# A change to a kernel

A Trainium2 kernel in raw Bass. Each change is traced through the code before it is run; then its result is given, and at the end why.

## The reference

~~~python
import numpy as np
import jax
import jax.numpy as jnp
def _softmax(x, axis=-1):
    return jax.nn.softmax(x, axis=axis)
def _gelu(x):
    return jax.nn.gelu(x, approximate=True)
def _silu(x):
    return jax.nn.silu(x)
def _sigmoid(x):
    return jax.nn.sigmoid(x)
def _layernorm(x, axis=-1, eps=1e-05):
    m = jnp.mean(x, axis=axis, keepdims=True)
    v = jnp.var(x, axis=axis, keepdims=True)
    return (x - m) / jnp.sqrt(v + eps)
def _scatter_add(tgt, idx, src, axis=0):
    return tgt.at[idx].add(src)
def _segment_sum(src, seg, n):
    return jax.ops.segment_sum(src, seg, n)
kernel_name = 'mk_adaln_d1_jaxref_r8_7c9596'
def setup_inputs(seed: int=0):
    np.random.seed(seed)
    _w = jnp.asarray
    def _L0_attn_setup():
        import jax, jax.numpy as jnp
        import numpy as np
        D_MODEL = 128
        N_HEADS = 16
        D_HEAD = D_MODEL // N_HEADS
        B, T = (2, 256)
        EPS = 1e-05
        key = jax.random.key(seed)
        ks = jax.random.split(key, 5)
        s = 1.0 / np.sqrt(D_MODEL)
        return {'x': jax.random.normal(ks[0], (B, T, D_MODEL), dtype=jnp.float32), 'W_q': jax.random.normal(ks[1], (D_MODEL, D_MODEL), dtype=jnp.float32) * s, 'W_k': jax.random.normal(ks[2], (D_MODEL, D_MODEL), dtype=jnp.float32) * s, 'W_v': jax.random.normal(ks[3], (D_MODEL, D_MODEL), dtype=jnp.float32) * s, 'W_o': jax.random.normal(ks[4], (D_MODEL, D_MODEL), dtype=jnp.float32) * s, 'gn_weight': jnp.ones((D_MODEL,), dtype=jnp.float32), 'gn_bias': jnp.zeros((D_MODEL,), dtype=jnp.float32)}
    _L0_attn_in = _L0_attn_setup()
    def _L0_ffn_setup():
        import jax, jax.numpy as jnp
        import numpy as np
        B, S, H = (8, 128, 128)
        FF = 512
        E = 8
        TOP_K = 2
        LN_EPS = 1e-12
        def _layernorm(x, w, b):
            mu = jnp.mean(x, axis=-1, keepdims=True)
            var = jnp.mean(jnp.square(x - mu), axis=-1, keepdims=True)
            return (x - mu) * jax.lax.rsqrt(var + LN_EPS) * w + b
        key = jax.random.key(seed)
        ks = jax.random.split(key, 8)
        sc_h = 1.0 / np.sqrt(H)
        sc_ff = 1.0 / np.sqrt(FF)
        return {'hidden_states': jax.random.normal(ks[0], (B, S, H), jnp.float32), 'router_w': jax.random.normal(ks[1], (E, H), jnp.float32) * sc_h, 'router_b': jnp.zeros((E,), jnp.float32), 'w1': jax.random.normal(ks[2], (E, FF, H), jnp.float32) * sc_h, 'b1': jax.random.normal(ks[3], (E, FF), jnp.float32) * 0.01, 'w2': jax.random.normal(ks[4], (E, H, FF), jnp.float32) * sc_ff, 'b2': jax.random.normal(ks[5], (E, H), jnp.float32) * 0.01, 'ln_w': jnp.ones((H,), jnp.float32), 'ln_b': jnp.zeros((H,), jnp.float32)}
    _L0_ffn_in = _L0_ffn_setup()
    _L0_c = _w((lambda *s: np.random.randn(*s).astype(np.float32) * 0.05)(4, 128))
    _L0_wmod = _w((lambda *s: np.random.randn(*s).astype(np.float32) * 0.05)(128, 6 * 128) * 128 ** (-0.5))
    _d = {'L0_attn_x': _L0_attn_in['x'], 'L0_attn_W_q': _L0_attn_in['W_q'], 'L0_attn_W_k': _L0_attn_in['W_k'], 'L0_attn_W_v': _L0_attn_in['W_v'], 'L0_attn_W_o': _L0_attn_in['W_o'], 'L0_attn_gn_weight': _L0_attn_in['gn_weight'], 'L0_attn_gn_bias': _L0_attn_in['gn_bias'], 'L0_ffn_router_w': _L0_ffn_in['router_w'], 'L0_ffn_router_b': _L0_ffn_in['router_b'], 'L0_ffn_w1': _L0_ffn_in['w1'], 'L0_ffn_b1': _L0_ffn_in['b1'], 'L0_ffn_w2': _L0_ffn_in['w2'], 'L0_ffn_b2': _L0_ffn_in['b2'], 'L0_ffn_ln_w': _L0_ffn_in['ln_w'], 'L0_ffn_ln_b': _L0_ffn_in['ln_b'], 'L0_c': _L0_c, 'L0_wmod': _L0_wmod}
    _x0 = _d['L0_attn_x']
    _d['L0_attn_x'] = jax.random.normal(jax.random.fold_in(jax.random.key(seed), 1), (4, 1024, 128), dtype=_x0.dtype)
    del _x0
    return _d
def reference(L0_attn_x, L0_attn_W_q, L0_attn_W_k, L0_attn_W_v, L0_attn_W_o, L0_attn_gn_weight, L0_attn_gn_bias, L0_ffn_router_w, L0_ffn_router_b, L0_ffn_w1, L0_ffn_b1, L0_ffn_w2, L0_ffn_b2, L0_ffn_ln_w, L0_ffn_ln_b, L0_c, L0_wmod):
    def _L0_attn_ref(x, W_q, W_k, W_v, W_o, gn_weight, gn_bias):
        import jax, jax.numpy as jnp
        import numpy as np
        D_MODEL = 128
        N_HEADS = 16
        D_HEAD = D_MODEL // N_HEADS
        B, T = (2, 256)
        EPS = 1e-05
        b, t, dm = x.shape
        h, dh = (N_HEADS, D_HEAD)
        gammas = 1.0 - 2.0 ** (-5.0 - jnp.arange(h, dtype=jnp.float32))
        q = (x @ W_q.T).reshape(b, t, h, dh)
        k = (x @ W_k.T).reshape(b, t, h, dh)
        v = (x @ W_v.T).reshape(b, t, h, dh)
        idx = jnp.arange(t)
        diff = idx[:, None] - idx[None, :]
        pow_ = jnp.maximum(diff, 0).astype(jnp.float32)
        decay = jnp.where(diff >= 0, gammas[:, None, None] ** pow_, 0.0)
        scale = jnp.sqrt(jnp.float32(dh))
        attn = jnp.einsum('bihd,bjhd->bhij', q, k) * decay[None] / scale
        y = jnp.einsum('bhij,bjhd->bihd', attn, v)
        mean = y.mean(axis=(1, 3), keepdims=True)
        var = y.var(axis=(1, 3), keepdims=True)
        yn = (y - mean) / jnp.sqrt(var + EPS)
        yn = yn.reshape(b, t, dm) * gn_weight + gn_bias
        return yn @ W_o.T
    def _L0_ffn_ref(hidden_states, router_w, router_b, w1, b1, w2, b2, ln_w, ln_b):
        import jax, jax.numpy as jnp
        import numpy as np
        B, S, H = (8, 128, 128)
        FF = 512
        E = 8
        TOP_K = 2
        LN_EPS = 1e-12
        def _layernorm(x, w, b):
            mu = jnp.mean(x, axis=-1, keepdims=True)
            var = jnp.mean(jnp.square(x - mu), axis=-1, keepdims=True)
            return (x - mu) * jax.lax.rsqrt(var + LN_EPS) * w + b
        b, s, h = hidden_states.shape
        flat = hidden_states.reshape(-1, h)
        logits = flat @ router_w.T + router_b
        topk_vals, topk_idx = jax.lax.top_k(logits, TOP_K)
        topk_w = jax.nn.softmax(topk_vals, axis=-1)
        out = jnp.zeros_like(flat)
        n_exp = w1.shape[0]
        for e in range(n_exp):
            cw = jnp.sum(jnp.where(topk_idx == e, topk_w, 0.0), axis=-1)
            y = jax.nn.gelu(flat @ w1[e].T + b1[e], approximate=False)
            y = y @ w2[e].T + b2[e]
            out = out + y * cw[:, None]
        out = out.reshape(b, s, h) + hidden_states
        return _layernorm(out, ln_w, ln_b)
    x = L0_attn_x
    mod = (_silu(L0_c) @ L0_wmod).reshape(L0_c.shape[0], 6, 1, -1)
    sa, ca, ga, sb, cb, gb = (mod[:, 0], mod[:, 1], mod[:, 2], mod[:, 3], mod[:, 4], mod[:, 5])
    ga = (2 * (ga >= 0) - 1) * jnp.maximum(jnp.abs(ga), 0.25)
    gb = (2 * (gb >= 0) - 1) * jnp.maximum(jnp.abs(gb), 0.25)
    h = _layernorm(x, axis=-1) * (1 + ca) + sa
    x = x + ga * _L0_attn_ref(h, L0_attn_W_q, L0_attn_W_k, L0_attn_W_v, L0_attn_W_o, L0_attn_gn_weight, L0_attn_gn_bias)
    h = _layernorm(x, axis=-1) * (1 + cb) + sb
    x = x + gb * _L0_ffn_ref(h, L0_ffn_router_w, L0_ffn_router_b, L0_ffn_w1, L0_ffn_b1, L0_ffn_w2, L0_ffn_b2, L0_ffn_ln_w, L0_ffn_ln_b)
    return x
_drawn_inputs = setup_inputs
def setup_inputs(seed=0):
    import zlib
    import numpy as np
    out = dict(_drawn_inputs(seed))
    spreads = {'L0_attn_gn_weight': (1.0, 0.2),
     'L0_attn_gn_bias': (0.0, 0.312),
     'L0_ffn_router_b': (0.0, 0.371),
     'L0_ffn_ln_w': (1.0, 0.2),
     'L0_ffn_ln_b': (0.0, 0.359)}
    factors = {'L0_ffn_b1': 49.789, 'L0_ffn_b2': 34.184}
    for name, (base, spread) in spreads.items():
        noise = np.random.default_rng([zlib.crc32(name.encode()), seed]).standard_normal(out[name].shape)
        drawn = base * np.exp(spread * noise) if base else spread * noise
        out[name] = jnp.asarray(drawn.astype(out[name].dtype))
    for name, factor in factors.items():
        out[name] = (out[name] * factor).astype(out[name].dtype)
    return out
~~~

## The kernel

This version passes the check below. Parts that the changes do not touch are left out, as marked.

~~~python
from contextlib import ExitStack
import numpy as np
import concourse.bass as bass
from concourse import mybir
F32 = mybir.dt.float32
I32 = mybir.dt.int32
ACT = mybir.ActivationFunctionType
ALU = mybir.AluOpType
AX = mybir.AxisListType
P = 128
HEADS = 16
DH = P // HEADS
BATCHES = 4
# ... lines 14 to 22 stand in the diff
TOKENS = TILES * P
TOP_K = 2
SLOTS = 256
NS = SLOTS // P
REGION = TOKENS + SLOTS
NOWHERE = 8 * TOKENS
ROW = P + 2
WIDE = 4
RING = 4
STEPS = TOP_K * TOKENS // SLOTS + EXPERTS - 1
ROUNDS = -(-STEPS // RING)
LAST_ROUND = STEPS - RING * (ROUNDS - 1)
EPS = 1e-5
# ... lines 36 to 58 stand in the diff
        "token": np.arange(P)[:, None] + P * np.arange(TILES)[None, :],
        "rank": np.tile(np.arange(EXPERTS, 0, -1.0)[None, :], (P, 1)),
        "decay": decay,
    }
    return {k: np.ascontiguousarray(v, np.float32) for k, v in tables.items()}
def plan_tables():
    e = np.arange(EXPERTS)
    tables = {
        "fill": np.tile(SLOTS * np.arange(TOKENS // SLOTS), EXPERTS),
        "upto": (e[None, :] <= e[:, None]).ravel(),
        "step": np.repeat(np.arange(STEPS), EXPERTS),
        "index": np.arange(STEPS),
        "start": REGION * e,
    }
    return {k: np.ascontiguousarray(v, np.float32) for k, v in tables.items()}
# ... lines 74 to 76 left out
def offsets(widths):
    at, out = 0, {}
    for name, n in widths:
        out[name] = (at, at + n)
        at += n
    return out, at
def build(nc, x, weights, consts, experts, plan, out):
# ... lines 84 to 88 left out
    with ExitStack() as ctx:
        def sb(name, cols, parts=P, dtype=F32):
            return ctx.enter_context(nc.sbuf_tensor(name, [parts, cols], dtype))
# ... lines 92 to 95 left out
        def const(name):
            return CONST[:, const_at[name][0]:const_at[name][1]]
        def wgt(name):
            return WGT[:, weight_at[name][0]:weight_at[name][1]]
        X = sb("X", TILES * P)
        YT = sb("YT", TILES * P)
        ROWS = [sb(f"ROWS_{k}", TILES * ROW) for k in range(TOP_K)]
        stat = sb("stat", TILES * 6)
        ystat = sb("ystat", TILES * 6)
        xstat = sb("xstat", TILES * 6)
        mean1, rstd1 = sb("mean1", TILES), sb("rstd1", TILES)
        mean2, rstd2 = sb("mean2", TILES), sb("rstd2", TILES)
        var = sb("var", TILES)
        half = sb("half", TILES)
        minus_half = sb("minus_half", TILES)
        silu = sb("silu", 3 * BATCHES)
        silu_bc = sb("silu_bc", BATCHES * P)
        shiftT, scaleT = sb("shiftT", TILES), sb("scaleT", TILES)
        MOD = sb("MOD", BATCHES * 4 * P)
        gate = sb("gate", 2 * BATCHES * P)
        WOG = sb("WOG", BATCHES * P)
# ... lines 117 to 119 left out
        h0 = [sb(f"h0_{p}", P) for p in range(2)]
        hT = [sb(f"hT_{p}", P) for p in range(2)]
        QK = [sb(f"QK_{p}", 2 * P) for p in range(2)]
        Qm = [sb(f"Qm_{p}", HEADS * P) for p in range(2)]
# ... lines 124 to 132 stand in the diff
        h2t = [sb(f"h2t_{g}", WIDE * P) for g in range(2)]
        BE = TPB * EXPERTS
        route = sb("route", 4 * BE)
        CHOSEN = sb("CHOSEN", BE)
        CHOSEN_BEFORE = sb("CHOSEN_BEFORE", EXPERTS)
        chosen_sum = sb("chosen_sum", EXPERTS)
        topv = sb("topv", 4 * TPB)
        slotf = sb("slotf", TOP_K * TPB)
        SLOT = sb("SLOT", TOP_K * TILES, dtype=I32)
# ... lines 142 to 147 left out
        IN = [sb(f"IN_{r}", NS * ROW) for r in range(RING)]
        EW = [sb(f"EW_{r}", EXPERT_COLS) for r in range(RING)]
        DEST = [sb(f"DEST_{p}", NS, dtype=I32) for p in range(2)]
        INT = [sb(f"INT_{p}", SLOTS) for p in range(2)]
# ... lines 152 to 158 stand in the diff
        BB, QB, KB, YB = bank[0], bank[1], bank[2], bank[3]
        TB = QB[:, 2 * P:3 * P]
        SC = bank[4:8]
        x_loaded = [sem(f"x_loaded{b}") for b in range(BATCHES)]
        decay_loaded, gm_read = sem("decay_loaded"), sem("gm_read")
        const_loaded, wgt_loaded = sem("const_loaded"), sem("wgt_loaded")
        dve_chain, act_step, pool_step, silu_ready = sem("dve_chain"), sem("act_step"), sem("pool_step"), sem("silu_ready")
        tick_done = sem("tick_done")
        var_ready, rstd_ready = sem("var_ready"), sem("rstd_ready")
        mod_ready, mod_read = sem("mod_ready"), sem("mod_read")
        h0_ready, h0T_ready, hT_ready = sem("h0_ready"), sem("h0T_ready"), sem("hT_ready")
        qk_ps, qk_ready, kv_ready, qm_ready = sem("qk_ps"), sem("qk_ready"), sem("kv_ready"), sem("qm_ready")
        qm2_ready = sem("qm2_ready")
        kvs_ready, qd_ready = sem("kvs_ready"), sem("qd_ready")
        sc_ready, p_ready = sem("sc_ready"), sem("p_ready")
        u_ready, um_ready, s_ready = sem("u_ready"), sem("um_ready"), sem("s_ready")
        y_ready, YT_ready = sem("y_ready"), sem("YT_ready")
# ... lines 176 to 194 left out
        fin_a, fin_b, fin_ready, stored = sem("fin_a"), sem("fin_b"), sem("fin_ready"), sem("stored")
        block = ctx.enter_context(nc.Block())
        def need(eng, s, value):
            if isinstance(value, int) and value <= 0:
# ... lines 199 to 211 stand in the diff
                if stage:
                    stages(stage, t)
        def stages(stage, t):
            if isinstance(t, int):
# ... lines 216 to 218 left out
        def expert_loop(eng, step):
            for r in range(RING):
                step(r, r)
            with eng.Fori(1, ROUNDS - 1) as turn:
# ... lines 223 to 226 left out
        def cols(tensor, t, n=P):
            return tensor[:, t * n:(t + 1) * n] if isinstance(t, int) else tensor[:, bass.ds(t * n, n)]
        def last_tile(t):
            return isinstance(t, int) and t == TILES - 1
        def near_end(t):
            return isinstance(t, int) and t >= TILES - 2
        @block.sync
        def _(sp):
# ... lines 235 to 261 left out
            sp.wait_ge(scattered, 16 * TOP_K * TILES)
# ... lines 263 to 265 left out
            back_v = returned.rearrange("(k g n p) d -> g p k n d", k=TOP_K, n=WIDE, p=P)
            out_v = out.rearrange("b (g n p) d -> (b g) p n d", n=WIDE, p=P)
            def load_back(g):
                need(sp, sum_a, g - 3)
                dst = BACK[g % 4].rearrange("p (k n d) -> p k n d", k=TOP_K, d=P)
                for k in range(TOP_K):
                    sp.dma_start(dst[:, k], back_v[g][:, k]).then_inc(back_loaded[g % 4], 16)
# ... lines 273 to 275 left out
            for g in range(TILES // WIDE):
                load_back(g)
            for g in range(TILES // WIDE):
                store(g)
            sp.wait_ge(stored, 16 * TILES // WIDE)
# ... lines 281 to 291 stand in the diff
            nc.gpsimd.memset(pad[:, :, P:ROW], float(NOWHERE)).then_inc(pool_step, 1)
            step = [0]
            def rsqrt(dst, src):
                step[0] += 1
                pool.wait_ge(var_ready, step[0])
                n = dst.shape[1]
                nc.gpsimd.tensor_tensor(dst, src, minus_half[:, 0:n], ALU.pow).then_inc(rstd_ready, 1)
            def rsqrt_tiles(dst, b):
                at = slice(b * TPB, (b + 1) * TPB)
                rsqrt(dst[:, at], var[:, at])
# ... lines 302 to 320 stand in the diff
                if s == 4:
                    rsqrt_tiles(rstd2, b)
                    pool.wait_ge(rstd_ready, BATCHES + 2 * b + 2)
                    at = slice(b * TPB, (b + 1) * TPB)
                    nc.gpsimd.tensor_tensor(mean2[:, at], mean2[:, at], rstd2[:, at], ALU.mult).then_inc(shift2_ready, 1)
                if s >= 11:
                    if s == 11:
                        pool.wait_ge(slot_ready, b + 1)
                        pool.wait_ge(row_ready, 2 * TOP_K * (b + 1))
                    for n in range((s - 11) * TPB // 4, (s - 10) * TPB // 4):
                        t = b * TPB + n
                        for k in range(TOP_K):
                            at = (b * TOP_K + k) * TPB + n
                            nc.gpsimd.indirect_dma_start(
                                dispatch, bass.IndirectOffsetOnAxis(SLOT[:, at:at + 1], 0),
# ... lines 336 to 338 left out
            phases_a_b(pool, a_step, b_stage, early)
            def send_back(i, r):
# ... lines 341 to 343 left out
                nc.gpsimd.tensor_tensor(tick[:, 0:1], tick[:, 1:2], tick[:, 1:2], ALU.add).then_inc(tick_done, 1)
                for n in range(NS):
                    nc.gpsimd.indirect_dma_start(
                        returned, bass.IndirectOffsetOnAxis(DEST[p][:, n:n + 1], 0),
                        RES[p][:, n * P:(n + 1) * P], None,
                        bounds_check=TOP_K * TOKENS - 1, oob_is_err=False).then_inc(sent_back[p], 16)
            expert_loop(pool, send_back)
            def add_residual(g):
                pool.wait_ge(fin_b, g + 1)
                nc.gpsimd.tensor_tensor(fin[g], fin[g], YT[:, g * WIDE * P:(g + 1) * WIDE * P], ALU.add)\
                    .then_inc(fin_ready, 1)
            for b in range(BATCHES):
                rsqrt_tiles(rstd1, b)
# ... lines 357 to 362 left out
        def _(act):
            act.wait_ge(wgt_loaded, 16)
            nc.scalar.activation(silu[:, 0:BATCHES], wgt("cT"), ACT.Exp, scale=-1.0).then_inc(act_step, 1)
            def front(u, p):
                need(act, h0T_ready, u + 1)
                need(act, kv_ready, u - 1)
                nc.scalar.activation(hT[p][:, :], TB[:, 0:P], ACT.Identity, bias=cols(shiftT, u, 1),
# ... lines 370 to 386 stand in the diff
                if isinstance(t, int):
                    stages(b_stage, t)
                if not near_end(t):
                    front(t + 2, p)
                y_back(t)
            def norm_y(g, b):
                act.wait_ge(gn_ready, b + 1)
                need(act, att_ready, g - 1)
                for n in range(WIDE):
                    last = nc.scalar.activation(yn[g % 2][:, n * P:(n + 1) * P], cols(YT, g * WIDE + n), ACT.Identity,
                                                bias=gsc[:, 4 * b:4 * b + 1], scale=gsc[:, 4 * b + 3:4 * b + 4])
                last.then_inc(yn_ready, 1)
            def normalise_x2(b, p):
                act.wait_ge(shift2_ready, b + 1)
                need(act, h2_ready, 2 * (b - 1) + p + 1)
                for n in range(WIDE):
                    t = b * TPB + p * WIDE + n
                    last = nc.scalar.activation(hn[p][:, n * P:(n + 1) * P], cols(X, t), ACT.Identity,
                                                bias=cols(mean2, t, 1), scale=cols(rstd2, t, 1))
                last.then_inc(n2_ready, 1)
            def h2_back(g, p):
                act.wait_ge(h2T_ready, g + 1)
                need(act, lg_ready, g // 2)
                nc.scalar.activation(h2t[p][:, :], BB[:, :], ACT.Copy).then_inc(h2t_ready, 1)
                for k in range(TOP_K):
                    dst = ROWS[k][:, g * WIDE * ROW:(g + 1) * WIDE * ROW].rearrange("p (n d) -> p n d", d=ROW)
# ... lines 413 to 449 left out
            for b in range(BATCHES):
                act.wait_ge(shift_ready, b + 1)
                for g in (2 * b, 2 * b + 1):
                    for n in range(WIDE):
                        t = g * WIDE + n
                        last = nc.scalar.activation(fin[g][:, n * P:(n + 1) * P], ROWS[0][:, t * ROW:t * ROW + P],
                                                    ACT.Identity, bias=cols(mean1, t, 1), scale=cols(rstd1, t, 1))
                    last.then_inc(fin_a, 1)
        @block.tensor
        def _(pe):
            mm = nc.tensor.matmul
            pe.wait_ge(wgt_loaded, 16)
            pe.wait_ge(silu_ready, 1)
            for n in range(2):
                mm(BB[:, n * BATCHES:(n + 1) * BATCHES], wgt("wmod")[:, n * P:(n + 1) * P],
                   silu[:, 2 * BATCHES:3 * BATCHES], start=True, stop=True, skip_group_check=True)\
                    .then_inc(mod_ready, 1)
            for b in range(BATCHES):
                mm(SC[b][:, :], cols(silu_bc, b), wgt("wmod")[:, 2 * P:6 * P],
                   start=True, stop=True).then_inc(mod_ready, 1)
            def transpose_in(u, p):
                need(pe, h0_ready, u + 1)
# ... lines 472 to 522 stand in the diff
                pe.wait_ge(yn_ready, g + 1)
                if p == 0:
                    need(pe, rank_read, b)
                else:
                    pe.wait_ge(x2_ready, g)
                for n in range(WIDE):
                    last = mm(BB[:, n * P:(n + 1) * P], yn[p][:, n * P:(n + 1) * P], cols(WOG, b), start=True,
                              stop=True, skip_group_check=True)
                last.then_inc(att_ready, 1)
            def h2_transpose(b, p):
# ... lines 533 to 538 left out
                for n in range(WIDE):
                    at = slice(n * P, (n + 1) * P)
                    last = nc.tensor.transpose(BB[:, at], h2[p][:, at], const("ident"))
                last.then_inc(h2T_ready, 1)
            def b_stage(b, s):
# ... lines 544 to 552 left out
                if s == 8:
                    pe.wait_ge(h2t_ready, 2 * b + 2)
                    for t in range(TPB):
                        at = t % WIDE * P
                        last = mm(BB[:, t * EXPERTS:(t + 1) * EXPERTS], h2t[t // WIDE][:, at:at + P], wgt("rwT"),
                                  start=True, stop=True, skip_group_check=True)
                    last.then_inc(lg_ready, 1)
                if s == 10:
# ... lines 561 to 563 left out
                    mm(BB[:, 0:BE], const("before"), CHOSEN[:, :], start=True, stop=False, skip_group_check=True)
                    tiles = lambda ap, n: ap.unsqueeze(1).broadcast_to((P, n, EXPERTS))
                    for n in range(TPB - 1):
                        mm(BB[:, (n + 1) * EXPERTS:BE], const("ones"),
                           tiles(CHOSEN[:, n * EXPERTS:(n + 1) * EXPERTS], TPB - 1 - n), start=False, stop=False,
                           skip_group_check=True)
                    last = mm(BB[:, 0:BE], const("ones"), tiles(CHOSEN_BEFORE[:, :], TPB), start=False, stop=True,
                              skip_group_check=True)
                    last.then_inc(rank_ready, 1)
# ... lines 573 to 582 stand in the diff
            pe.wait_ge(total_ready, BATCHES)
            mm(bank[6][:, 0:EXPERTS], const("ones"), CHOSEN_BEFORE[:, :], start=True, stop=True)\
                .then_inc(count_ready, 1)
            pe.wait_ge(plan_ready, 3)
            def transpose_rows(r):
                for n in range(NS):
                    last = nc.tensor.transpose(bank[4 + r % 2][:, n * P:(n + 1) * P], IN[r][:, n * ROW:n * ROW + P],
                                               const("ident"))
                last.then_inc(inT_ps, 1)
            def expert_step(i, r):
                p = r % 2
                for f in range(FC):
# ... lines 595 to 597 left out
                    mm(bank[f][:, 0:SLOTS], EW[r][:, f * P:(f + 1) * P], INT[p][:, :], start=True, stop=True)\
                        .then_inc(hid_ps, 1)
            def second_layer(i, r):
                p = r % 2
                need(pe, res_ready, i - 1)
                for n in range(NS):
                    for f in range(FC):
                        if n == 0:
                            need(pe, hid_ready, i * FC + f + 1)
                        last = mm(bank[6 + p][:, n * P:(n + 1) * P], HID[f][:, n * P:(n + 1) * P],
                                  EW[r][:, FF + f * P:FF + (f + 1) * P], start=(f == 0), stop=(f == FC - 1),
                                  skip_group_check=True)
                last.then_inc(moe_ready, 1)
# ... lines 611 to 630 left out
        def _(dve):
# ... lines 632 to 637 left out
            def moments(stats, mean, variance, tmp, eps, sign=1.0):
# ... lines 639 to 645 left out
                v.scalar_tensor_tensor(out=variance, in0=tmp, scalar=0.25, in1=variance, op0=ALU.mult,
                                       op1=ALU.add).then_inc(var_ready, 1)
# ... lines 648 to 653 left out
            v.tensor_copy(silu_bc[:, :].rearrange("p (b m) -> p b m", b=BATCHES),
                          silu[:, 2 * BATCHES:3 * BATCHES].unsqueeze(2).broadcast_to((P, BATCHES, P)))\
             .then_inc(silu_ready, 1)
            def first_stats(b):
                dve.wait_ge(x_loaded[b], 16)
                for t in range(b * TPB, (b + 1) * TPB):
                    last = v.bn_stats(cols(stat, t, 6), cols(X, t))
                link(last)
                at = slice(b * TPB, (b + 1) * TPB)
                moments(stat[:, b * TPB * 6:(b + 1) * TPB * 6], mean1[:, at], var[:, at], half[:, at], EPS)
            first_stats(0)
# ... lines 665 to 667 left out
            v.tensor_scalar(scaleT[:, :].rearrange("p (b t) -> p b t", b=BATCHES), per_batch(ca), 1.0, None,
                            ALU.add).then_inc(mod_read, 1)
            mod = MOD[:, :].rearrange("p (b k d) -> p b k d", b=BATCHES, k=4)
            three = lambda tensor: tensor[:, 0:BATCHES * P].rearrange("p (b d) -> p b d", b=BATCHES)
            spread = lambda ap: ap.unsqueeze(1).broadcast_to((P, BATCHES, P))
            def clamp_gate(k):
                g = mod[:, :, k, :]
                hi = gate[:, BATCHES * P:].rearrange("p (b d) -> p b d", b=BATCHES)
                link(v.scalar_tensor_tensor(out=hi, in0=g, scalar=-1.0, in1=g, op0=ALU.mult, op1=ALU.max))
                link(v.tensor_scalar(hi, hi, 0.25, None, ALU.max))
# ... lines 678 to 686 stand in the diff
                    link(v.tensor_tensor(three(WOG), three(gate), spread(wgt("woT")), ALU.mult))
                    link(v.tensor_scalar(mod[:, :, 2, :], mod[:, :, 2, :], 1.0, None, ALU.add))
                    for k in range(TOP_K):
                        dst = ROWS[k][:, :].rearrange("p (t d) -> p t d", d=ROW)[:, :, P]
                        link(v.tensor_scalar(dst, const("token"), float(k * TOKENS), None, ALU.add))
                    dve.wait_ge(rstd_ready, BATCHES)
            def normalise(u, p):
                need(dve, h0T_ready, u - 1)
                v.tensor_scalar(h0[p][:, :], cols(X, u), cols(mean1, u, 1), cols(rstd1, u, 1), ALU.subtract,
                                ALU.mult).then_inc(h0_ready, 1)
# ... lines 697 to 733 stand in the diff
                    y_stats(TILES - 1)
                dve.wait_ge(ystat_ready, (b + 1) * TPB)
                ys = ystat[:, b * TPB * 6:(b + 1) * TPB * 6].rearrange("p (n s) -> p n s", s=3)
# ... lines 737 to 739 left out
                v.tensor_reduce(mean_c, mu, AX.X, ALU.add)
                link(v.tensor_tensor(sq, mu, mu, ALU.mult))
                v.tensor_scalar(mean_c, mean_c, 1.0 / (2 * TPB), None, ALU.mult)
                link(v.scalar_tensor_tensor(out=sq, in0=sq, scalar=P / 2.0, in1=m2, op0=ALU.mult, op1=ALU.add))
                link(v.tensor_reduce(square_c, sq, AX.X, ALU.add))
                v.tensor_scalar(square_c, square_c, 1.0 / SEQ, None, ALU.mult).then_inc(gmean_ready, 1)
            mean_h, square_h, var_h, rstd_h = [lambda b, n=n: gsc[:, 4 * b + n:4 * b + n + 1] for n in range(4)]
            def head_variance(b):
# ... lines 748 to 752 left out
                v.tensor_scalar(var_h(b), var_h(b), EPS, None, ALU.add).then_inc(var_ready, 1)
            def norm_affine(b):
                dve.wait_ge(rstd_ready, BATCHES + 2 * b + 1)
                link(v.tensor_scalar(rstd_h(b), rstd_h(b), wgt("gn_w"), None, ALU.mult))
                link(v.tensor_tensor(mean_h(b), mean_h(b), rstd_h(b), ALU.mult))
                v.tensor_scalar(mean_h(b), mean_h(b), -1.0, wgt("gn_b"), ALU.mult, ALU.add).then_inc(gn_ready, 1)
            def residual(b, p):
# ... lines 760 to 762 left out
                v.tensor_tensor(x4, BB[:, :], x4, ALU.add).then_inc(x2_ready, 1)
                dve.wait_ge(x2_ready, g + 1)
                for n in range(WIDE):
                    t = g * WIDE + n
                    last = v.bn_stats(cols(xstat, t, 6), cols(X, t))
                if p == 1:
                    link(last)
                    at = slice(b * TPB, (b + 1) * TPB)
# ... lines 771 to 794 left out
            def first_choice(b):
                dve.wait_ge(lg_ready, b + 1)
                v.tensor_tensor(te(0), BB[:, 0:BE].rearrange("p (t e) -> p t e", e=EXPERTS), over(wgt("r_b")),
                                ALU.add).then_inc(lg_read, 1)
# ... lines 799 to 808 left out
            def weights_and_slots(b):
# ... lines 810 to 812 left out
                v.tensor_tensor(te(0), BB[:, 0:BE].rearrange("p (t e) -> p t e", e=EXPERTS),
                                over(const("region")), ALU.add).then_inc(rank_read, 1)
                dve.wait_ge(exp_out, b + 1)
                link(v.tensor_scalar(per_tile(2), per_tile(3), 1.0, None, ALU.add))
# ... lines 817 to 820 left out
                v.tensor_reduce(slotf[:, 0:TPB], te(1), AX.X, ALU.add)
                v.tensor_reduce(slotf[:, TPB:], te(3), AX.X, ALU.add)
                link(v.tensor_tensor(weight[1], weight[0], per_tile(3), ALU.mult))
                v.tensor_copy(SLOT[:, b * TOP_K * TPB:(b + 1) * TOP_K * TPB], slotf[:, :]).then_inc(slot_ready, 1)
                link(v.tensor_reduce(chosen_sum[:, :], CHOSEN[:, :].rearrange("p (t e) -> p e t", e=EXPERTS), AX.X,
                                     ALU.add))
                v.tensor_tensor(CHOSEN_BEFORE[:, :], CHOSEN_BEFORE[:, :], chosen_sum[:, :], ALU.add)\
                 .then_inc(total_ready, 1)
            def b_stage(b, s):
# ... lines 830 to 832 left out
                    work[s](b)
                if s in (3, 4):
                    residual(b, s - 3)
# ... lines 836 to 842 stand in the diff
                dve.wait_ge(mod_ready, 3 + b)
                v.tensor_copy(MOD[:, b * 4 * P:(b + 1) * 4 * P], SC[b][:, :]).then_inc(mod_read, 1)
            keys_values(0, 0)
            dve.wait_ge(decay_loaded, 16)
            phases_a_b(dve, step, b_stage, early)
            dve.wait_ge(count_ready, 1)
            dve.wait_ge(plan_loaded, 16)
            at, work = 0, {}
            for name, n in [("count", EXPERTS), ("steps", EXPERTS), ("upto", EXPERTS), ("end", EXPERTS),
                            ("past", STEPS * EXPERTS), ("spent", STEPS * EXPERTS), ("expert", STEPS),
                            ("start", STEPS), ("used", STEPS), ("skip", STEPS), ("begun", EXPERTS * (TOKENS // SLOTS))]:
                work[name] = plan_w[:, at:at + n]
                at += n
            table = lambda name: PLAN[:, plan_at[name][0]:plan_at[name][1]]
            pairs = lambda ap, n: ap.rearrange("p (a b) -> p a b", b=n)
            per_row = lambda ap, n: ap.unsqueeze(2).broadcast_to((1, ap.shape[1], n))
            per_col = lambda ap, n: ap.unsqueeze(1).broadcast_to((1, n, ap.shape[1]))
            FS = TOKENS // SLOTS
            link(v.tensor_copy(work["count"], bank[6][0:1, 0:EXPERTS]))
            link(v.tensor_tensor(work["end"], work["count"], table("start"), ALU.add))
# ... lines 863 to 865 left out
            link(v.tensor_reduce(work["steps"], pairs(work["begun"], FS), AX.X, ALU.add))
# ... lines 867 to 894 left out
            def take_dest(i, r):
# ... lines 896 to 905 left out
                for n in range(NS):
                    w = n * ROW + P + 1
                    last = v.tensor_scalar(RES[p][:, n * P:(n + 1) * P], RES[p][:, n * P:(n + 1) * P],
                                           IN[r][:, w:w + 1], None, ALU.mult)
                last.then_inc(res_ready, 1)
# ... lines 911 to 919 left out
            def add_results(g):
                dve.wait_ge(back_loaded[g % 4], 16 * TOP_K * (g // 4 + 1))
                back, rows = BACK[g % 4], ROWS[0][:, g * WIDE * ROW:(g + 1) * WIDE * ROW]
                rows = rows.rearrange("p (n d) -> p n d", d=ROW)[:, :, 0:P]
                half_of = WIDE * P
                h = four(hn[g % 2][:, :])
                v.tensor_tensor(h, four(back[:, 0:half_of]), four(back[:, half_of:]), ALU.add).then_inc(sum_a, 1)
                dve.wait_ge(sum_a, g + 1)
                v.tensor_tensor(rows, h, rows, ALU.add).then_inc(sum_b, 1)
                dve.wait_ge(sum_b, g + 1)
                for n in range(WIDE):
                    t = g * WIDE + n
                    last = v.bn_stats(cols(fstat, t, 6), ROWS[0][:, t * ROW:t * ROW + P])
                return last
            def last_moments(b):
                at = slice(b * TPB, (b + 1) * TPB)
                moments(fstat[:, b * TPB * 6:(b + 1) * TPB * 6], mean1[:, at], var[:, at], half[:, at], EPS_FFN)
            def shift(b):
                at = slice(b * TPB, (b + 1) * TPB)
                dve.wait_ge(rstd_ready, 3 * BATCHES + b + 1)
                v.scalar_tensor_tensor(out=mean1[:, at], in0=mean1[:, at], scalar=-1.0, in1=rstd1[:, at],
                                       op0=ALU.mult, op1=ALU.mult).then_inc(shift_ready, 1)
            def scale(b):
                for g in (2 * b, 2 * b + 1):
                    dve.wait_ge(fin_a, g + 1)
                    v.tensor_tensor(four(fin[g]), four(fin[g]), all4(cols(LNW, b)), ALU.mult).then_inc(fin_b, 1)
# ... lines 946 to 955 left out
def kernel(**inputs):
# ... lines 957 to 960 left out
    def rows(name):
        return np.tile(arr(name)[None, :], (P, 1))
# ... lines 963 to 988 left out
~~~

## The check

Each version is built for the chip and then run in the instruction-level simulator with its race detector on. The run must end, and the outputs must be finite and agree with the reference within bounds. A version can fail by a data race, a semaphore race, a deadlock, NaN or inf, wrong values, a read of memory that it has not written, or a refusal by the build. The simulator fills memory that was never written with NaN and refuses most reads of bytes that still belong to an earlier tile.

## Change 1, to the kernel above

~~~diff
--- before.py
+++ after.py
@@ -14,9 +14,13 @@
 SEQ = 1024
 TILES = BATCHES * SEQ // P
 TPB = SEQ // P
+C = 64
+CPT = P // C
 GROUPS = 4
 HPG = HEADS // GROUPS
-LANE = 32 + DH
+HALF = HEADS // 2
+POOL_HEADS = 10
+LANE = 64 + DH
 EXPERTS = 8
 FF = 512
 FC = FF // P
@@ -36,23 +40,24 @@
 EPS_FFN = 1e-12
 STAGES = 15
 AB_STEPS = TILES + STAGES
-EARLY = 4
+PEELED = 2
 def shape_constants():
     gamma = 1.0 - 2.0 ** (-5.0 - np.arange(HEADS, dtype=np.float64))
     head = np.arange(P) // DH
-    j, i = np.arange(P)[:, None], np.arange(P)[None, :]
+    j, i = np.arange(C)[:, None], np.arange(C)[None, :]
     decay = np.where(i >= j, gamma[:, None, None] ** np.maximum(i - j, 0), 0.0) / np.sqrt(DH)
-    decay = decay.transpose(1, 0, 2).reshape(P, HEADS * P)
-    last = np.arange(TILES) % TPB == TPB - 1
+    decay = np.tile(decay.transpose(1, 0, 2).reshape(C, HEADS * C), (CPT, 1))
+    qdec = np.tile(gamma[head][:, None] ** (i + 1) / np.sqrt(DH), (1, CPT))
+    chunk = np.arange(TILES * CPT)
     tables = {
         "ident": np.eye(P),
         "same_head": (head[:, None] == head[None, :]),
         "head_mean": (head[:, None] == head[None, :]) / DH,
-        "qdec": gamma[head][:, None] ** (i + 1) / np.sqrt(DH),
-        "kdec": gamma[head][None, :] ** (P - 1 - j),
+        "qdec": qdec,
+        "qdec_first": np.where(np.arange(P)[None, :] < C, 0.0, qdec),
+        "kdec": np.tile(gamma[head][None, :] ** (C - 1 - j), (CPT, 1)),
         "of_head": (head[:, None] == np.arange(HEADS)[None, :]),
-        "carry": np.where(last[None, :], 0.0, gamma[head][:, None] ** P),
-        "keep": np.tile(1.0 - last[None, :], (P, 1)),
+        "carry": np.where(chunk[None, :] % (TPB * CPT) == 0, 0.0, gamma[head][:, None] ** C),
         "before": (np.arange(P)[:, None] < np.arange(P)[None, :]),
         "ones": np.ones((P, P)),
         "region": np.tile(REGION * np.arange(EXPERTS)[None, :], (P, 1)),
@@ -124,9 +129,9 @@
         Qd = [sb(f"Qd_{p}", P) for p in range(2)]
         V = [sb(f"V_{p}", GROUPS * HPG * LANE) for p in range(2)]
         Kd = [sb(f"Kd_{p}", P) for p in range(2)]
-        PR = [sb(f"PR_{p}", HEADS * P) for p in range(2)]
-        UM = sb("UM", P)
-        STATE = [sb(f"STATE_{p}", P) for p in range(2)]
+        PR = [sb(f"PR_{p}", HEADS * C) for p in range(2)]
+        UM = sb("UM", CPT * P)
+        STATE = [sb(f"STATE_{n}", GROUPS * 64) for n in range(2 * CPT)]
         yn = [sb(f"yn_{g}", WIDE * P) for g in range(2)]
         hn = [sb(f"hn_{g}", WIDE * P) for g in range(2)]
         h2 = [sb(f"h2_{g}", WIDE * P) for g in range(2)]
@@ -152,7 +157,7 @@
         HID = [sb(f"HID_{f}", SLOTS) for f in range(FC)]
         RES = [sb(f"RES_{p}", SLOTS) for p in range(2)]
         tick = sb("tick", 2)
-        BACK = [PR[r // 2][:, r % 2 * TOP_K * WIDE * P:(r % 2 + 1) * TOP_K * WIDE * P] for r in range(4)]
+        BACK = [buffer[:, 0:TOP_K * WIDE * P] for buffer in PR + V]
         fin = [Qm[g // 4][:, g % 4 * WIDE * P:(g % 4 + 1) * WIDE * P] for g in range(TILES // WIDE)]
         fstat = sb("fstat", TILES * 6)
         bank = [ctx.enter_context(nc.psum_tensor(f"bank{n}", [P, 512], F32)) for n in range(8)]
@@ -199,13 +204,17 @@
                 return
             eng.wait_ge(s, value)
         def phases_a_b(eng, step, stage, early=None):
-            for t in range(EARLY):
+            def peeled(t, n):
                 step(t, t % 2)
                 if early:
-                    early(t)
-            with eng.Fori(EARLY // 2, TPB // 2) as pair:
+                    early(n)
+            for t in range(PEELED):
+                peeled(t, t)
+            with eng.Fori(PEELED // 2, (TPB - PEELED) // 2) as pair:
                 step(2 * pair, 0)
                 step(2 * pair + 1, 1)
+            for t in range(TPB - PEELED, TPB):
+                peeled(t, t - TPB + 2 * PEELED)
             for t in range(TPB, AB_STEPS):
                 if t < TILES:
                     step(t, t % 2)
@@ -281,11 +290,12 @@
         @block.gpsimd
         def _(pool):
             nc.gpsimd.memset(minus_half[:, :], -0.5).then_inc(pool_step, 1)
-            nc.gpsimd.memset(STATE[0][:, :], 0.0).then_inc(pool_step, 1)
+            for n in range(2 * CPT):
+                nc.gpsimd.memset(STATE[n][:, :], 0.0).then_inc(pool_step, 1)
             nc.gpsimd.memset(CHOSEN_BEFORE[:, :], 0.0).then_inc(pool_step, 1)
             nc.gpsimd.memset(tick[:, :], 0.0).then_inc(pool_step, 1)
             nc.gpsimd.memset(PADDING[:, :], 0.0).then_inc(pool_step, 1)
-            pool.wait_ge(pool_step, 5)
+            pool.wait_ge(pool_step, 8)
             for p in range(2):
                 nc.gpsimd.memset(V[p][:, :], 0.0).then_inc(pool_step, 1)
             pad = PADDING[:, :].rearrange("p (n d) -> p n d", d=ROW)
@@ -302,19 +312,21 @@
             rsqrt_tiles(rstd1, 0)
             def queries(u, p):
                 need(pool, qk_ready, u + 1)
-                need(pool, sc_ready, GROUPS * (u - 1))
-                nc.gpsimd.tensor_tensor(Qm[p][:, 0:HEADS // 2 * P].rearrange("p (h i) -> p h i", i=P),
-                                        QK[p][:, 0:P].unsqueeze(1).broadcast_to((P, HEADS // 2, P)),
-                                        const("of_head")[:, 0:HEADS // 2].unsqueeze(2)
-                                        .broadcast_to((P, HEADS // 2, P)), ALU.mult).then_inc(qm_ready, 1)
+                need(pool, sc_ready, 2 * (u - 1))
+                nc.gpsimd.tensor_tensor(Qm[p][:, 0:POOL_HEADS * P].rearrange("p (h i) -> p h i", i=P),
+                                        QK[p][:, 0:P].unsqueeze(1).broadcast_to((P, POOL_HEADS, P)),
+                                        const("of_head")[:, 0:POOL_HEADS].unsqueeze(2)
+                                        .broadcast_to((P, POOL_HEADS, P)), ALU.mult).then_inc(qm_ready, 1)
                 need(pool, y_ready, u - 1)
-                nc.gpsimd.tensor_tensor(Qd[p][:, :], QK[p][:, 0:P], const("qdec"), ALU.mult).then_inc(qd_ready, 1)
+                first = isinstance(u, int) and u % TPB == 0
+                nc.gpsimd.tensor_tensor(Qd[p][:, :], QK[p][:, 0:P], const("qdec_first" if first else "qdec"),
+                                        ALU.mult).then_inc(qd_ready, 1)
             def a_step(t, p):
                 if not last_tile(t):
                     queries(t + 1, 1 - p)
-            def early(t):
-                if t + 1 < BATCHES:
-                    rsqrt_tiles(rstd1, t + 1)
+            def early(n):
+                if n + 1 < BATCHES:
+                    rsqrt_tiles(rstd1, n + 1)
             def b_stage(b, s):
                 if s == 1:
                     rsqrt(gsc[:, 4 * b + 3:4 * b + 4], gsc[:, 4 * b + 2:4 * b + 3])
@@ -370,17 +382,22 @@
                                      scale=cols(scaleT, u, 1)).then_inc(hT_ready, 1)
             def queries_keys(u, p):
                 need(act, qk_ps, u + 1)
-                need(act, sc_ready, GROUPS * (u - 1))
+                need(act, sc_ready, 2 * (u - 1))
                 need(act, qd_ready, u - 1)
                 nc.scalar.activation(QK[p][:, :], QB[:, 0:2 * P], ACT.Copy).then_inc(qk_ready, 1)
                 need(act, qk_ready, u + 1)
-                for h in range(HEADS // 2, HEADS):
+                for h in range(POOL_HEADS, HEADS):
                     last = nc.scalar.activation(Qm[p][:, h * P:(h + 1) * P], QK[p][:, 0:P], ACT.Copy,
                                                 scale=const("of_head")[:, h:h + 1])
                 last.then_inc(qm2_ready, 1)
             def y_back(t):
                 need(act, y_ready, t + 1)
-                nc.scalar.activation(cols(YT, t), YB[:, 0:P], ACT.Copy).then_inc(YT_ready, 1)
+                for g in range(GROUPS):
+                    for c in range(CPT):
+                        src = YB[64 * (g % 2) + 32 * c:64 * (g % 2) + 32 * (c + 1), g // 2 * C:(g // 2 + 1) * C]
+                        dst = cols(YT[32 * g:32 * (g + 1), :], 2 * t + c, C)
+                        last = nc.scalar.activation(dst, src, ACT.Copy)
+                last.then_inc(YT_ready, 1)
             def step(t, p):
                 if not last_tile(t):
                     queries_keys(t + 1, 1 - p)
@@ -472,51 +489,67 @@
                 need(pe, hT_ready, u)
                 need(pe, qk_ready, u)
                 nc.tensor.transpose(TB, h0[p][:, :], const("ident")).then_inc(h0T_ready, 1)
-            def project(u, p):
+            def project_qk(u, p):
                 need(pe, hT_ready, u + 1)
                 need(pe, qk_ready, u)
                 mm(QB[:, 0:P], wgt("wqT"), hT[p][:, :], start=True, stop=True)
                 mm(QB[:, P:2 * P], wgt("wkT"), hT[p][:, :], start=True, stop=True, skip_group_check=True)\
                     .then_inc(qk_ps, 1)
+            def project_kv(u, p):
                 need(pe, kvs_ready, u)
-                need(pe, um_ready, u - 1)
+                need(pe, um_ready, u)
                 mm(KB[:, 0:2 * P], hT[p][:, :], WGT[:, weight_at["wvT"][0]:weight_at["wkT2"][1]],
                    start=True, stop=True, skip_group_check=True).then_inc(kv_ready, 1)
             def scores(t, p):
                 need(pe, qm_ready, t + 1)
-                for g in range(GROUPS):
-                    if g == GROUPS // 2:
+                q = Qm[p][:, :].rearrange("p (h i) -> p h i", i=P)
+                for s in range(2):
+                    if s == 1:
                         need(pe, qm2_ready, t + 1)
-                    need(pe, p_ready, GROUPS * (t - 1) + g + 1)
-                    mm(SC[g][:, :], QK[p][:, P:2 * P], Qm[p][:, g * HPG * P:(g + 1) * HPG * P], start=True,
-                       stop=True).then_inc(sc_ready, 1)
+                    need(pe, p_ready, 2 * (t - 2) + s + 1)
+                    for c in range(CPT):
+                        at = slice(c * C, (c + 1) * C)
+                        last = mm(SC[2 * p + s][at, :], QK[p][:, P + c * C:P + (c + 1) * C],
+                                  q[:, s * HALF:(s + 1) * HALF, at], start=True, stop=True)
+                    last.then_inc(sc_ready, 1)
             def state_update(t, p):
-                need(pe, kvs_ready, min(t + 2, TILES) if isinstance(t, int) else t + 2)
+                need(pe, kvs_ready, t + 1)
                 need(pe, um_ready, t)
-                values = V[p][:, :].rearrange("p (h c) -> p h c", c=LANE)[:, :, 0:DH]
-                mm(KB[:, 2 * P:3 * P], Kd[p][:, :], values, start=True, stop=True, skip_group_check=True)\
-                    .then_inc(u_ready, 1)
+                values = V[p][:, :].rearrange("p (h c) -> p h c", c=LANE)
+                for c in range(CPT):
+                    last = mm(KB[:, (2 + c) * P:(3 + c) * P], Kd[p][:, :], values[:, :, 32 * c:32 * c + DH],
+                              start=True, stop=True, skip_group_check=True)
+                last.then_inc(u_ready, 1)
             def outputs(t, p):
                 need(pe, YT_ready, t)
                 need(pe, qd_ready, t + 1)
-                need(pe, s_ready, t)
-                mm(YB[:, 0:P], STATE[p][:, :], Qd[p][:, :], start=True, stop=False, skip_group_check=True)
-                need(pe, p_ready, GROUPS * (t + 1))
+                need(pe, s_ready, 2 * t + 1)
+                out_at = lambda g: (slice(64 * (g % 2), 64 * (g % 2 + 1)), slice(g // 2 * C, (g // 2 + 1) * C))
+                for c in range(CPT):
+                    for g in range(GROUPS):
+                        rows, at = out_at(g)
+                        mm(YB[rows, at], STATE[2 * p + c][:, 64 * g:64 * (g + 1)], Qd[p][:, c * C:(c + 1) * C],
+                           start=(c == 0), stop=False, skip_group_check=True)
                 for a in range(HPG):
                     for g in range(GROUPS):
-                        at, h = g * HPG * LANE + 32 * a, g * HPG + a
-                        last = mm(YB[32 * g:32 * (g + 1), 0:P], V[p][:, at:at + 32], PR[p][:, h * P:(h + 1) * P],
+                        if a == 0 and g % 2 == 0:
+                            need(pe, p_ready, 2 * t + g // 2 + 1)
+                        rows, at = out_at(g)
+                        col, h = g * HPG * LANE + 64 * a, g * HPG + a
+                        last = mm(YB[rows, at], V[p][:, col:col + 64], PR[p][:, h * C:(h + 1) * C],
                                   start=False, stop=(a == HPG - 1), skip_group_check=True)
                 last.then_inc(y_ready, 1)
             def step(t, p):
                 if not last_tile(t):
-                    project(t + 1, 1 - p)
+                    project_qk(t + 1, 1 - p)
+                state_update(t, p)
                 scores(t, p)
+                if not last_tile(t):
+                    project_kv(t + 1, 1 - p)
                 if not near_end(t):
                     transpose_in(t + 2, p)
                 if isinstance(t, int):
                     stages(b_stage, t)
-                state_update(t, p)
                 outputs(t, p)
             def attend(b, p):
                 g = 2 * b + p
@@ -573,10 +606,11 @@
             pe.wait_ge(const_loaded, 16)
             pe.wait_ge(mod_read, 2)
             transpose_in(0, 0)
-            project(0, 0)
+            project_qk(0, 0)
+            project_kv(0, 0)
             transpose_in(1, 1)
             pe.wait_ge(mod_read, 2 + BATCHES)
-            pe.wait_ge(pool_step, 8)
+            pe.wait_ge(pool_step, 11)
             phases_a_b(pe, step, None)
             for t in range(TILES, AB_STEPS):
                 stages(b_stage, t)
@@ -678,9 +712,11 @@
                 link(v.tensor_scalar(three(gate), g, 0.0, 2.0, ALU.is_ge, ALU.mult))
                 link(v.scalar_tensor_tensor(out=gate[:, 0:BATCHES * P], in0=gate[:, 0:BATCHES * P], scalar=-1.0,
                                             in1=gate[:, BATCHES * P:], op0=ALU.add, op1=ALU.mult))
-            def early(t):
-                if t + 1 < BATCHES:
-                    first_stats(t + 1)
+            def early(n):
+                if n + 1 < BATCHES:
+                    first_stats(n + 1)
+                    if n == 1:
+                        dve.wait_ge(rstd_ready, 2)
                 else:
                     dve.wait_ge(mod_read, 2 + BATCHES)
                     clamp_gate(0)
@@ -697,37 +733,49 @@
             def keys_values(u, p):
                 need(dve, y_ready, u - 1)
                 need(dve, kv_ready, u + 1)
-                v.tensor_copy(V[p][:, :].rearrange("p (h c) -> p h c", c=LANE)[:, :, 0:DH],
-                              KB[:, 0:P].rearrange("p (h d) -> p h d", d=DH))
+                for c in range(CPT):
+                    rows = slice(c * C, (c + 1) * C)
+                    v.tensor_copy(V[p][rows, :].rearrange("p (h c) -> p h c", c=LANE)[:, :, 32 * c:32 * c + DH],
+                                  KB[rows, 0:P].rearrange("p (h d) -> p h d", d=DH))
                 v.tensor_tensor(Kd[p][:, :], KB[:, P:2 * P], const("kdec"), ALU.mult).then_inc(kvs_ready, 1)
             def mask(t, p):
-                for g in range(GROUPS):
-                    need(dve, sc_ready, GROUPS * t + g + 1)
-                    if g == 0:
+                for s in range(2):
+                    need(dve, sc_ready, 2 * t + s + 1)
+                    if s == 0:
                         need(dve, y_ready, t - 1)
-                    at = slice(g * HPG * P, (g + 1) * HPG * P)
-                    v.tensor_tensor(PR[p][:, at], SC[g][:, :], const("decay")[:, at], ALU.mult).then_inc(p_ready, 1)
+                    at = slice(s * HALF * C, (s + 1) * HALF * C)
+                    v.tensor_tensor(PR[p][:, at], SC[2 * p + s][:, :], const("decay")[:, at], ALU.mult)\
+                     .then_inc(p_ready, 1)
             def state(t, p):
                 need(dve, u_ready, t + 1)
-                need(dve, s_ready, t)
-                v.scalar_tensor_tensor(out=UM[:, :], in0=KB[:, 2 * P:3 * P], scalar=cols(const("keep"), t, 1),
-                                       in1=const("same_head"), op0=ALU.mult, op1=ALU.mult).then_inc(um_ready, 1)
-                need(dve, um_ready, t + 1)
-                need(dve, y_ready, t)
-                v.scalar_tensor_tensor(out=STATE[1 - p][:, :], in0=STATE[p][:, :], scalar=cols(const("carry"), t, 1),
-                                       in1=UM[:, :], op0=ALU.mult, op1=ALU.add).then_inc(s_ready, 1)
+                need(dve, s_ready, 2 * t)
+                v.tensor_tensor(UM[:, :].rearrange("p (c d) -> p c d", c=CPT),
+                                KB[:, 2 * P:4 * P].rearrange("p (c d) -> p c d", c=CPT),
+                                const("same_head").unsqueeze(1).broadcast_to((P, CPT, P)), ALU.mult)\
+                 .then_inc(um_ready, 1)
+                for c in range(CPT):
+                    if c == 0:
+                        need(dve, um_ready, t + 1)
+                        need(dve, y_ready, t)
+                    else:
+                        need(dve, s_ready, 2 * t + 1)
+                    view = lambda n: STATE[n][:, :].rearrange("p (g d) -> p g d", d=64)[:, :, 32 * (n % 2):32 * (n % 2 + 1)]
+                    v.scalar_tensor_tensor(out=view((2 * p + c + 1) % 4), in0=view(2 * p + c),
+                                           scalar=cols(const("carry"), 2 * t + c, 1),
+                                           in1=UM[:, c * P:(c + 1) * P].rearrange("p (g d) -> p g d", d=32),
+                                           op0=ALU.mult, op1=ALU.add).then_inc(s_ready, 1)
             def y_stats(t):
                 v.bn_stats(cols(ystat, t, 6), cols(YT, t)).then_inc(ystat_ready, 1)
             def step(t, p):
+                if not near_end(t):
+                    normalise(t + 2, p)
+                state(t, p)
+                need(dve, YT_ready, t)
+                mask(t, p)
                 if not last_tile(t):
                     keys_values(t + 1, 1 - p)
-                if not near_end(t):
-                    normalise(t + 2, p)
-                need(dve, YT_ready, t)
-                mask(t, p)
                 if not (isinstance(t, int) and t == 0):
                     y_stats(t - 1)
-                state(t, p)
             def head_moments(b):
                 if b == BATCHES - 1:
                     dve.wait_ge(YT_ready, TILES)
@@ -836,7 +884,7 @@
                 if s in (5, 6):
                     hidden(b, s - 5)
             dve.wait_ge(rstd_ready, 1)
-            dve.wait_ge(pool_step, 8)
+            dve.wait_ge(pool_step, 11)
             normalise(0, 0)
             normalise(1, 1)
             for b in range(BATCHES):
~~~

### Trace

1. The hunks in the diff's order.
   - Constants: `C = 64`, `CPT = 2`, `HALF = 8`, `POOL_HEADS = 10`, `LANE` 40 to 72, and `PEELED = 2` replaces `EARLY = 4`.
   - Tables: `decay` becomes [128, 1024], `qdec` and `kdec` are tiled per chunk, `qdec_first` is new, `keep` goes, `carry` has 64 columns.
   - Buffers: PR 1024 columns, UM 256, four STATE of 256, V 1152. BACK moves to `PR + V`.
   - `phases_a_b`: tiles 0, 1, 6 and 7 are peeled, with `early` numbers 0 to 3.
   - Pool: four STATE memsets, `pool_step` 8 and 11, `queries` split at head 10, `qdec_first`.
   - Act: heads 10 to 15, and `y_back` in eight pieces.
   - PE: `project` is split in two; scores, state update and outputs run per chunk in banks KB, YB and SC.
   - DVE: keys_values, mask, state and step order change; a `rstd_ready` wait of 2 is added.

2. Tables and space. `qdec` is [128,64] tiled to [128,128]; `kdec` and `decay` are [64,·] tiled down the partitions. Column changes are PR -2048, V +1024, UM +128, STATE +768, `decay` -1024, `qdec_first` +128, and `carry` against `keep` 0, so SBUF use falls. Each BACK slice is 1024 columns, and both PR (1024) and V (1152) hold it. Whether omitted lines alias PR or V is not visible.

3. Loop and `early`. `Fori(1, 3)` gives t = 2..5, and t = 6, 7 follow with n = 6-8+4 = 2 and 3. Is the first chunk of a batch ever met with a symbolic index? `queries(t + 1)` inside the loop has u = 3..6, while u = 8 comes from peeled t = 7, so `first` is true there. DVE runs `first_stats` 1, 2, 3 at n = 0, 1, 2. `normalise(8)` at t = 6 follows the wait `rstd_ready` 2, which Pool's `early(0)` supplies. `normalise(16)` follows the wait for BATCHES at n = 3. Pool's waits on `var_ready` 2, 3, 4 match. Nothing here blocks.

4. `pool_step`: 1 + 4 + 1 + 1 + 1 = 8, plus two V memsets = 10, plus pad = 11. Both waits agree, so V and STATE are zero before DVE or PE touches them.

5. V windows. Head (g, a) sits at 288g + 72a + 32c, and the window is 288g + 64a .. +63. Relative to the window, data lies at 8a + 32c. For a = 2 the window is 128..191: head 1 ends at 111 and head 3 starts at 216, so no neighbour enters. Rows of chunk c are nonzero only at 32c, so `V.T @ PR` puts chunk c in output rows 32c + 8a + d. `y_back` reads 64(g%2) + 32c with columns 64(g//2) and writes YT rows 32g, columns 64(2t + c). The mapping is consistent.

6. Scores and mask. Each matmul writes [64, 512], one full bank, at partitions 0 or 64 of SC[2p+s]. The wait `p_ready >= 2(t-2)+s+1` releases exactly the mask of tile t-2. For s = 0 heads 0..7 all come from Pool (`qm_ready`); for s = 1 both Pool and Act are awaited. Qm reuse at tile u waits `sc_ready` 2(u-1), which is scores(u-2). That matches.

7. Bank KB between PE and DVE. `state_update(t)` waits `kvs_ready` t+1, so DVE has finished reading K and V of tile t. `project_kv(t+1)` waits `um_ready` t+1, so the UM read is over. Every PE write to KB is therefore separated from DVE reads, and no collision follows. hT[p] for u waits `kv_ready` u-1, the last reader project_kv(u-2).

8. Deadlock. At step t, PE's `project_kv(t+1)` needs state(t), which needs `u_ready` t+1 (already issued by PE) and `y_ready` t (outputs(t-1), earlier). DVE's keys_values(t+1) needs `kv_ready` t+2, issued before outputs(t). mask(t) needs scores(t), which needs only Pool and Act work of step t-1. At t = 0: u_ready 1, um_ready 1, kv_ready 2, all reachable. No cycle.

9. State recursion. STATE[2p+c] feeds STATE[(2p+c+1)%4]; the 32-column half follows n%2. For t = 1 (p = 1): c = 0 takes STATE[2] to STATE[3], c = 1 takes STATE[3] to STATE[0], with waits `s_ready` 2, then 3. outputs(t) waits 2t + 1, covering STATE[2p] (count 2t) and STATE[2p+1] (count 2t+1). Overwrites wait `y_ready` t, which covers outputs(t-1). `carry` 0 at chunks 0, 16, ... together with zeroed `qdec_first` resets a batch. The tensor_tensor has a single PSUM input.

10. Output accumulation in YB. The lines are
`mm(YB[rows, at], STATE[2 * p + c][...], Qd[...], start=(c == 0), stop=False, ...)`, with c outside and g inside. Is a start flag safe for several regions of one bank? `out_at` gives g = 0: rows 0..63, columns 0..63; g = 1: rows 64..127, columns 0..63; g = 2: rows 0..63, columns 64..127; g = 3: rows 64..127, columns 64..127. So g = 0 and g = 2 share quadrants 0 and 1 of one bank, and g = 1 and g = 3 share quadrants 2 and 3. The Trainium skill's page "PSUM — Partial Sum Buffer" states that a first matmul clears written-bits over the whole 2 KiB bank on the quadrants it writes, and that two open groups there cannot both use it.

11. By hand for tile t = 1. (c0, g0) starts: writes columns 0..63, bits set. (c0, g1) does likewise in the upper rows. (c0, g2) starts: it clears the bits of columns 0..63 in quadrants 0 and 1, data kept. (c0, g3) clears those of g = 1. Then (c1, g0) with start False finds clear bits and overwrites rows 0..63, columns 0..63. Its stationary operand STATE[3] is zero in its first 32 columns of each group, so rows 0..31 become 0: the carried-state term of chunk 0 is erased. (c1, g1) does the same. Groups 2 and 3 keep their bits and add properly. The PR matmuls then add onto the damaged sum.

12. Does the loss matter? It hits heads 0..7 in the even chunk of every tile except where `qdec_first` makes the term zero already. With gamma up to 1 - 2^-12, the carried term holds most of those sums. The result is finite, since it is an overwrite by valid data. `skip_group_check=True` stands on these matmuls, so that check is skipped rather than satisfied.

13. Weighing. Semaphores, banks, shapes and buffer lifetimes closed on the printed lines. The certain fault on every schedule, since PE runs its matmuls in order, is the second start in each bank and quadrant of YB. The attention output is wrong for half the heads, and the gate's floor of 0.25 carries it into x. The forecast is finite wrong values. The remaining doubt is whether the simulator clears bits over the whole bank.

Verdict before the run: it gives wrong values (chance of passing: 17 in 100).

### Result

The version gave wrong values.

~~~text
output 0 (4, 1024, 128): relative error 1.041e-01 (under 2e-2 is asked for); farthest at (3, 931, 42): 1.6787434816360474 for 0.5896353125572205
~~~

## Trying a fix

Steps 10 and 11 found this fault. Relative error 1.041e-01 is finite, and token 931 is offset 35 of its tile, inside the even chunk that loses its carried term. The repair must let only the first matmul per bank and quadrant start, which is `g < 2`.

~~~diff
--- before.py
+++ after.py
@@ -530,5 +530,5 @@
                         rows, at = out_at(g)
                         mm(YB[rows, at], STATE[2 * p + c][:, 64 * g:64 * (g + 1)], Qd[p][:, c * C:(c + 1) * C],
-                           start=(c == 0), stop=False, skip_group_check=True)
+                           start=(c == 0 and g < 2), stop=False, skip_group_check=True)
                 for a in range(HPG):
                     for g in range(GROUPS):
~~~

With `g` 0 and 1 starting, the bits of all four quadrants of YB are cleared once per tile. Groups 2 and 3 then meet clear bits in columns 64 to 127 and overwrite, and every later matmul adds. No semaphore count, buffer or shape changes. The remaining risk is a smaller value error hidden under 1.041e-01; the state halves, V windows and chunk offsets agree on the printed lines. Chance of passing: 93 in 100.

The patched version passed the check.

The run confirms that one start per quadrant of YB gives values within bounds; the patched version was not run on a chip. It cures the fault: groups 2 and 3 keep their columns and gain no wait, and nothing of the change is given up. The cause's "must let only the first matmul per bank and quadrant start" is too strong: a later start is also safe once the earlier group's last accumulating matmul has been issued.

## Why change 1 failed

The deciding rule is the Trainium skill's PSUM page: a starting matmul clears written-bits over the whole bank on its quadrants. It is measured on trn2 and raises no error, so a chip would also give wrong numbers (not run). Before the change, one start over `YB[:, 0:P]` with all of `STATE[p]` opened every group at once, and all later matmuls accumulated.

The trace in hindsight. The forecast was right, for the real cause; steps 10 and 11 decided it. One statement in step 8 is false: mask(t) "needs scores(t), which needs only Pool and Act work of step t-1". `scores` also waits `need(pe, p_ready, 2 * (t - 2) + s + 1)`, the DVE mask of tile t-2, and on the PE queue follows `state_update`, which waits `kvs_ready` t+1 from DVE. Those are earlier DVE work, so no cycle results.

Step 12's "most of those sums" was an estimate and does not hold for every head: head 0 has gamma 1 - 2^-5, and at offset 35 the carried term has at most gamma^36, about 0.32, of the decay weight. The doubt left in step 13 is settled: the simulator clears bits bank-wide, and the patched version, which changes only the start flag, passes.

To carry over. When a change packs several accumulation groups into column ranges of one PSUM bank on shared quadrants, list the matmuls in issue order and check that no group's start falls between another group's start and its last accumulating matmul.
